# Patch transformer with mixture-of-experts routing, causal attention and retention layers

A Trainium2 kernel in raw Bass, and a series of changes to it. Each change is traced through the code, then its result is given.

The kernel runs as a series of stages over 32 images of 49 tokens, kept as 16 tiles of 98 rows; the stages that work by lanes take four steps, each handling one chunk of two tiles on each of two lanes. The sync engine loads data, the tensor engine does matmuls and transposes into PSUM halves, the scalar engine applies activations and copies, the vector engine does the elementwise work and the norm statistics, and the gpsimd engine computes `rstd`, keeps rows in `H` and issues indirect DMAs. In `route`, gating results become slot numbers, rows of `H` are scattered to `slots_in`, `experts` writes `slots_out`, and the next stage gathers the rows back. Per-lane semaphores order the engines by counts that grow with the step index. Dependent instructions on one engine are mostly ordered by `Chain.link`, which increments a step semaphore and waits for it.

## The inputs

The reference program's inputs, by name, type and shape:

~~~text
x: float32 [32, 3, 112, 112]
L0_tok_conv_w: float32 [192, 3, 16, 16]
L0_tok_conv_b: float32 [192]
L0_tok_pos_table: float32 [1024, 192]
L0_attn_Wq: float32 [192, 192]
L0_attn_Wk: float32 [64, 192]
L0_attn_Wv: float32 [64, 192]
L0_attn_Wo: float32 [192, 64]
L0_ffn_gate_w: float32 [32, 192]
L0_ffn_W1: float32 [32, 192, 512]
L0_ffn_b1: float32 [32, 512]
L0_ffn_W2: float32 [32, 512, 512]
L0_ffn_b2: float32 [32, 512]
L0_ffn_W3: float32 [32, 512, 64]
L0_ffn_b3: float32 [32, 64]
L0_ffn_Wl: float32 [32, 64, 192]
L0_ffn_bl: float32 [32, 192]
L1_attn_W_attn: float32 [192, 576]
L1_attn_b_attn: float32 [576]
L1_attn_W_proj: float32 [192, 192]
L1_attn_b_proj: float32 [192]
L1_ffn_Ws: float32 [192, 9]
L1_ffn_bs: float32 [9]
L1_ffn_W1: float32 [9, 192, 768]
L1_ffn_b1: float32 [9, 768]
L1_ffn_W2: float32 [9, 768, 192]
L1_ffn_b2: float32 [9, 192]
L2_attn_proj_w: float32 [192, 192]
L2_attn_proj_b: float32 [192]
L2_ffn_in_weight: float32 [768, 192]
L2_ffn_in_bias: float32 [768]
L2_ffn_out_weight: float32 [768, 192]
L3_attn_Wq: float32 [192, 768]
L3_attn_Wk: float32 [192, 768]
L3_attn_Wv: float32 [192, 384]
L3_attn_Wg: float32 [192, 384]
L3_attn_Wo: float32 [384, 192]
L3_attn_gn_weight: float32 [384]
L3_attn_gn_bias: float32 [384]
L3_ffn_router_w: float32 [192, 8]
L3_ffn_wi: float32 [8, 192, 768]
L3_ffn_wo: float32 [8, 768, 192]
~~~

## The kernel

This version passes the check below. Parts that the changes do not touch are left out, as marked.

~~~python
from contextlib import ExitStack
import numpy as np
import concourse.bass as bass
from concourse import mybir
F32 = mybir.dt.float32
I32 = mybir.dt.int32
BF16 = mybir.dt.bfloat16
ALU = mybir.AluOpType
ACT = mybir.ActivationFunctionType
AX = mybir.AxisListType.X
ds = bass.ds
B, L = 32, 49
D, DH = 192, 96
TR = 2 * L
NT = B // 2
CT = 2
NCH = NT // CT
CW = CT * TR
CB = CW // L
LANES = range(2)
NSTEP = NCH // 2
NTOK = B * L
PK = 3 * 16 * 16 // 128
SLOT = 128
HEADS, HD = 12, 16
RH, RQK, RV = 6, 128, 64
FF = 768
FM = FF // 128
EPS = 1e-5
NEG = -1.0e30
PSB = 512
HALF = PSB // 2
# ... lines 33 to 35 left out
MOE = {0: (32, 2), 1: (9, 1), 2: (8, 1)}
TMAX = max(max_tiles(*v) for v in MOE.values())
THR = (NTOK + SLOT - 1) // SLOT
def constants():
# ... lines 40 to 53 left out
    c["rank_order"] = np.tile(64.0 - np.arange(32, dtype=np.float32), (TR, 1))
    e = np.arange(32)
    c["exp_order"] = np.stack([SLOT * (e[:, None] < e[None]), 1 * (e[:, None] <= e[None])], 1).astype(np.float32)
    c["fills"] = np.tile(SLOT * np.arange(THR, dtype=np.float32), (32, 1))
# ... lines 58 to 79 left out
def hold(eng, sem, value):
    eng.wait_ge(sem, value)
    eng.nop(nofuse=True)
# ... lines 83 to 85 left out
    def start(self, i, before=0):
        self.n, self.base = 0, i * self.per_pass + before
    def link(self, ins, alone=False):
        self.n += 1
        ins.then_inc(self.sem, 1)
        if alone:
            hold(self.eng, self.sem, self.base + self.n)
        else:
            self.eng.wait_ge(self.sem, self.base + self.n)
    def end(self):
        assert self.n == self.per_pass, f"links per pass: {self.n}, not {self.per_pass}"
def build(nc, d, out):
    top = ExitStack()
    with top:
        def sb(name, shape, dt=F32):
            return top.enter_context(nc.sbuf_tensor(name, shape, dt))
        def dram(name, shape):
            return nc.dram_tensor(name, shape, F32).ap()
        ps = top.enter_context(nc.psum_tensor("ps", [128, 8, PSB], F32))
# ... lines 105 to 158 left out
        NA = NT + 2 * CT
        H = sb("H", [TR, NA, D])
# ... lines 161 to 201 left out
        def half(l, n, rows, cols):
            o = (8 * l + n) * HALF
            return ps_flat[0:rows, o:o + cols]
        def span(l, n, count, rows, cols):
            o = (8 * l + n) * HALF
            return ps_flat[0:rows, o:o + count * HALF].rearrange("p (c n) -> p c n", c=count)[:, :, 0:cols]
        class stage:
# ... lines 209 to 211 left out
            def semaphore(self, name):
                self.sems.append(nc.alloc_semaphore(name))
                return self.sems[-1]
            def block(self):
                return self.stack.enter_context(nc.Block())
# ... lines 217 to 221 left out
        def transpose_chunk(pe, src, l, n):
            for k in range(2):
                for j in range(CT):
                    mm = pe.transpose(half(l, n + k, DH, CW)[:, j * TR:(j + 1) * TR], src[:, j, k * DH:(k + 1) * DH],
                                      ident[0:TR, 0:TR])
            return mm
        def project(pe, xT, w, ncols, out_of, kk=2):
            for j in range(CT):
                for k in range(kk):
                    mm = pe.matmul(out_of(j), xT[:, k, j * TR:(j + 1) * TR], w[:, k, 0:ncols],
                                   start=(k == 0), stop=(k == kk - 1))
            return mm
        def project_wide(pe, l, n, rows, w, m, xT=None):
            for k in range(2):
                mm = pe.matmul(half(l, n, rows, CW), w[:, k, m:m + rows], hT[l][:, k, :], start=(k == 0), stop=(k == 1))
            return mm
        def norm_dve(dve, ch, S, l, i, src=None):
            for j in range(CT):
                ins = dve.bn_stats(stats[l][:, j, :], (src or A1)[l][:, j, :])
            ch.link(ins, alone=True)
            for j in range(CT):
                ins = dve.bn_aggr(mv[l][:, j, :], stats[l][:, j, :])
            ins.then_inc(S["stats_made"], 1)
        def norm_dve_end(dve, S, l, i, src=None, dst=None):
            dve.wait_ge(S["rstd_made"], i + 1)
            for j in range(CT):
                ins = dve.tensor_scalar((dst or A2)[l][:, j, :], (src or A1)[l][:, j, :], mv[l][:, j, 0:1], rstd[l][:, j:j + 1],
                                        ALU.subtract, ALU.mult)
            ins.then_inc(S["normed"], 1)
        def norm_pool(pool, ch, S, l, i):
            hold(pool, S["stats_made"], i + 1)
            ch.link(pool.tensor_scalar(rstd[l][:, :], mv[l][:, :, 1], EPS, None, ALU.add))
            pool.tensor_tensor(rstd[l][:, :], rstd[l][:, :], negh[0:TR, 0:CT], ALU.pow).then_inc(S["rstd_made"], 1)
        def lane_semaphores(ctx, stage_name, names):
            return [{n: ctx.semaphore(f"{stage_name}{l}_{n}") for n in names.split()} for l in LANES]
        def turn_act(act, S, l, n, i):
            act.wait_ge(S["tr_ps"], i + 1)
            act.activation(hT[l][:, :, :], span(l, n, 2, DH, CW), ACT.Copy).then_inc(S["hT_made"], 1)
        def keep(pool, S, l, i, norms):
            hold(pool, S["normed"], norms + 1)
            pool.tensor_copy(H[:, ds((i * 2 + l) * CT, CT), :], A2[l][:, :, :]).then_inc(S["kept"], 1)
        def gather(pool, ch, S, l, chunk, choices):
            ch.link(pool.tensor_copy(find[l][:, :, :], slot_of[:, :, ds(chunk * CT, CT)]), alone=True)
            for k in range(choices):
                for j in range(CT):
                    pool.indirect_dma_start(found[l][:, k, j, :], None, slots_out,
                                            bass.IndirectOffsetOnAxis(find[l][:, k, j:j + 1], 0)).then_inc(S["gathered"], 16)
        def end_gathers(pool, S, choices):
            for l in LANES:
                pool.wait_ge(S[l]["gathered"], (NSTEP + 1) * 16 * choices * CT)
        def combine_pool(pool, S, l, i, choices):
            hold(pool, S["gathered"], (i + 1) * (16 * choices * CT))
            pool.tensor_tensor(A0[l][:, :, :], found[l][:, 0, :, :],
                               bc(coef[:, 0, ds((i * 2 + l) * CT, CT)].unsqueeze(2), [TR, CT, D]),
                               ALU.mult).then_inc(S["first_made"], 1)
        def combine_dve(dve, ch, S, l, i, second):
            tiles = ds((i * 2 + l) * CT, CT)
            dve.wait_ge(S["first_made"], i + 1)
            ch.link(dve.tensor_tensor(A1[l][:, :, :], second, bc(coef[:, 1, tiles].unsqueeze(2), [TR, CT, D]), ALU.mult))
            dve.tensor_tensor(A0[l][:, :, :], A0[l][:, :, :], H[:, tiles, :], ALU.add).then_inc(S["found_used"], 1)
            dve.wait_ge(S["found_used"], i + 1)
            ch.link(dve.tensor_tensor(A1[l][:, :, :], A1[l][:, :, :], A0[l][:, :, :], ALU.add))
        def hidden_pe(pe, S, l, w1):
            for m in range(FM):
                mm = project_wide(pe, l, 2 + m, 128, w1, m * 128)
                if m % 2:
                    mm.then_inc(S["hid_ps"], 1)
        def hidden_act(act, S, l, i, bias):
            for m in range(FM):
                act.wait_ge(S["hid_ps"], i * (FM // 2) + m // 2 + 1)
                ins = act.activation(big[l][:, m * CW:(m + 1) * CW], half(l, 2 + m, 128, CW), ACT.Gelu, bias=bias[:, m:m + 1])
            ins.then_inc(S["hid_made"], 1)
        def mlp_out_pe(pe, S, l, i, w2):
            pe.wait_ge(S["hid_made"], i + 1)
            project(pe, big[l][:, :].rearrange("p (k n) -> p k n", k=FM), w2, D, lambda j: half(l, j, TR, D), FM).then_inc(
                S["mlp_ps"], 1)
        def setup():
            with stage() as ctx:
                sem = ctx.semaphore
                loaded, zeros_set = sem("loaded"), sem("zeros_set")
                dve_step = sem("dve_step")
# ... lines 303 to 309 left out
                def _(sp):
                    for dst, src in loads[:early]:
                        sp.dma_start(dst[:], src).then_inc(loaded, 16)
                    sp.wait_ge(loaded, full)
                @block.tensor
                def _(pe):
                    pe.wait_ge(loaded, full)
                    for k in range(2):
                        mm = pe.matmul(ps[0:TR, 0, 0:TR], tab["ropeT"][:, k, :], tab["ropeT"][:, k, :],
                                       start=(k == 0), stop=(k == 1))
                    mm.then_inc(rope_scores, 1)
                    pe.wait_ge(zeros_set, 1)
                    for k in range(2):
                        mm = pe.matmul(ps[0:TR, 1, 0:D], zeros[0:DH, 0:TR], tab["proj_w"][:, k, :],
                                       start=(k == 0), stop=(k == 1))
                    mm.then_inc(zero_proj, 1)
                    pe.wait_ge(rope_probs, 1)
                    pe.transpose(ps[0:TR, 2, 0:TR], sc[0][0:TR, 0:TR], ident[0:TR, 0:TR]).then_inc(turned, 1)
                @block.scalar
                def _(act):
                    act.wait_ge(shifted, 1)
                    act.activation(sc[0][0:TR, 0:TR], sc[0][0:TR, 0:TR], ACT.Exp).then_inc(exped, 1)
                @block.vector
                def _(dve):
                    ch = Chain(dve, dve_step)
                    dve.memset(common[:, :, :], 0.0).then_inc(zeros_set, 1)
                    dve.memset(H[:, NT:NA, :], 0.0)
                    dve.memset(coef[:, :, NT:NA], 0.0)
                    dve.memset(negh[:, :], -0.5)
                    dve.memset(slot_of[:, :, :], 0)
                    for u in range(2):
                        dve.memset(zT[u][64:65, :], 1.0)
                    dve.wait_ge(loaded, full)
                    dve.tensor_copy(before16[:, :], tab["before"][:, :])
                    dve.tensor_copy(ones16[:, :], tab["ones"][0:TR, 0:TR])
                    s = sc[0][0:TR, 0:TR]
                    dve.wait_ge(rope_scores, 1)
                    ch.link(dve.tensor_tensor(s, ps[0:TR, 0, 0:TR], tab["block_neg"][:, :], ALU.add))
                    ch.link(dve.tensor_reduce(small[0][0:TR, 0:1], s, AX, ALU.max))
                    dve.tensor_scalar(s, s, small[0][0:TR, 0:1], None, ALU.subtract).then_inc(shifted, 1)
                    dve.wait_ge(exped, 1)
                    ch.link(dve.tensor_reduce(small[0][0:TR, 1:2], s, AX, ALU.add))
                    ch.link(dve.reciprocal(small[0][0:TR, 2:3], small[0][0:TR, 1:2]))
                    dve.tensor_scalar(s, s, small[0][0:TR, 2:3], None, ALU.mult).then_inc(rope_probs, 1)
                    ch.link(dve.tensor_tensor(tab["pos"][:, :], tab["pos"][:, :], tab["conv_b"][:, :], ALU.add))
                    dve.wait_ge(zero_proj, 1)
                    dve.tensor_tensor(pbias[:, :], ps[0:TR, 1, 0:D], tab["proj_b"][:, :], ALU.add)
                    dve.wait_ge(turned, 1)
                    dve.tensor_copy(ropeP[:, :], ps[0:TR, 2, 0:TR])
        def embed_and_rope_attention():
            with stage() as ctx:
                S = lane_semaphores(ctx, "a", "patches_in emb_ps h0_made tr_ps hT_made v_ps v_made av_ps av_made o_ps "
                                    "stats_made rstd_made normed kept logits_ps logits_taken")
                dve_step, pool_step, cleared, loaded = map(ctx.semaphore, "a_dve_step a_pool_step a_cleared a_loaded".split())
                block = ctx.block()
                patches = [x[:, :].rearrange("p (k n) -> p k n", k=PK) for x in big]
                v = [x[0:TR, 0:CT * 64].rearrange("p (t n) -> p t n", t=CT) for x in big2]
                av = [x[0:64, 2 * CW:3 * CW] for x in big2]
                @block.sync
                def _(sp):
                    for l in LANES:
                        sp.dma_start(big[l][:, :], d["patches"][l]).then_inc(S[l]["patches_in"], 16)
                    with sp.Fori(1, NSTEP) as i:
                        for l in LANES:
                            hold(sp, S[l]["emb_ps"], i)
                            sp.dma_start(big[l][:, :], d["patches"][ds(i * 2 + l, 1)].rearrange("o p n -> (o p) n")
                                         ).then_inc(S[l]["patches_in"], 16)
                    for dst, src in loads[early:]:
                        sp.dma_start(dst[:], src).then_inc(loaded, 16)
                    sp.wait_ge(loaded, 16 * (len(loads) - early))
                @block.tensor
                def _(pe):
                    with pe.Fori(0, NSTEP) as i:
                        for l in LANES:
                            pe.wait_ge(S[l]["patches_in"], i * 16 + 16)
                            project(pe, patches[l], tab["conv_w"], D, lambda j: half(l, j, TR, D), PK).then_inc(
                                S[l]["emb_ps"], 1)
                        for l in LANES:
                            pe.wait_ge(S[l]["h0_made"], i + 1)
                            transpose_chunk(pe, A0[l], l, 2).then_inc(S[l]["tr_ps"], 1)
                        for l in LANES:
                            pe.wait_ge(S[l]["hT_made"], i * 2 + 1)
                            project(pe, hT[l], tab["wv0"], 64, lambda j: half(l, 4, TR, 128)[:, j * 64:(j + 1) * 64]).then_inc(
                                S[l]["v_ps"], 1)
                        for l in LANES:
                            pe.wait_ge(S[l]["v_made"], i + 1)
                            for j in range(CT):
                                mm = pe.matmul(half(l, 6, 64, CW)[:, j * TR:(j + 1) * TR], v[l][:, j, :], ropeP[:, :],
                                               start=True, stop=True)
                            mm.then_inc(S[l]["av_ps"], 1)
                        for l in LANES:
                            pe.wait_ge(S[l]["av_made"], i + 1)
                            for j in range(CT):
                                mm = pe.matmul(half(l, j, TR, D), av[l][:, j * TR:(j + 1) * TR], tab["wo0"][:, :],
                                               start=True, stop=True)
                            mm.then_inc(S[l]["o_ps"], 1)
                        for l in LANES:
                            pe.wait_ge(S[l]["normed"], i + 1)
                            transpose_chunk(pe, A2[l], l, 2).then_inc(S[l]["tr_ps"], 1)
                        for l in LANES:
                            pe.wait_ge(S[l]["hT_made"], i * 2 + 2)
                            project(pe, hT[l], tab["gate0"], 32, lambda j: half(l, 4, TR, 64)[:, j * 32:(j + 1) * 32]).then_inc(
                                S[l]["logits_ps"], 1)
                @block.scalar
                def _(act):
                    with act.Fori(0, NSTEP) as i:
                        for l in LANES:
                            turn_act(act, S[l], l, 2, i * 2)
                        for l in LANES:
                            act.wait_ge(S[l]["v_ps"], i + 1)
                            act.activation(big2[l][0:TR, 0:CT * 64], half(l, 4, TR, CT * 64), ACT.Copy).then_inc(
                                S[l]["v_made"], 1)
                        for l in LANES:
                            act.wait_ge(S[l]["av_ps"], i + 1)
                            act.activation(av[l], half(l, 6, 64, CW), ACT.Copy).then_inc(S[l]["av_made"], 1)
                        for l in LANES:
                            turn_act(act, S[l], l, 2, i * 2 + 1)
                @block.gpsimd
                def _(pool):
                    slots = [buf.rearrange("(t p n) d -> t p (n d)", p=64, n=16) for buf in (slots_in, slots_out)]
                    parts = slots[0].shape[0] // NSTEP
                    assert parts * NSTEP == slots[0].shape[0]
                    ch = Chain(pool, pool_step, 2)
                    for l in LANES:
                        pool.sem_inc(S[l]["kept"], 1)
                    with pool.Fori(0, NSTEP) as i:
                        ch.start(i)
                        for w in slots:
                            for n in range(parts):
                                pool.dma_start(w[ds(i * parts + n, 1)].rearrange("o p n -> (o p) n"),
                                               common[0:64, 0:NT, :].rearrange("p t n -> p (t n)")).then_inc(cleared, 16)
                        for l in LANES:
                            norm_pool(pool, ch, S[l], l, i)
                        for l in LANES:
                            keep(pool, S[l], l, i, i)
                        ch.end()
                    pool.wait_ge(cleared, 2 * NSTEP * parts * 16)
                @block.vector
                def _(dve):
                    ch = Chain(dve, dve_step, 4)
                    with dve.Fori(0, NSTEP) as i:
                        ch.start(i)
                        for l in LANES:
                            dve.wait_ge(S[l]["emb_ps"], i + 1)
                            dve.tensor_tensor(A0[l][:, :, :], span(l, 0, 2, TR, D),
                                              bc(tab["pos"][:, :].unsqueeze(1), [TR, CT, D]), ALU.add).then_inc(
                                S[l]["h0_made"], 1)
                        for l in LANES:
                            dve.wait_ge(S[l]["o_ps"], i + 1)
                            ch.link(dve.tensor_tensor(A1[l][:, :, :], span(l, 0, 2, TR, D), A0[l][:, :, :], ALU.add))
                            norm_dve(dve, ch, S[l], l, i)
                        for l in LANES:
                            dve.wait_ge(S[l]["kept"], i + 1)
                            norm_dve_end(dve, S[l], l, i)
                        for l in LANES:
                            dve.wait_ge(S[l]["logits_ps"], i + 1)
                            dve.tensor_scalar(logits[:, ds((i * 2 + l) * CT, CT), :],
                                              half(l, 4, TR, 64).rearrange("p (t n) -> p t n", t=CT),
                                              1.0, None, ALU.mult)
                        ch.end()
        def route(r):
            E, K = MOE[r]
            with stage() as ctx:
                sem = lambda n: ctx.semaphore(f"r{r}_{n}")
                dve_step, shifted, exped, masked, ranked, counted, tiles_known, starts_ps, slots_known, scattered = map(
                    sem, ("dve_step shifted exped masked ranked counted tiles_known starts_ps slots_known scattered").split())
                block = ctx.block()
                wide = lambda i: r_wide[i][:, 0:NT * E].rearrange("p (t e) -> p t e", t=NT)
                probs, cand, at_slot = wide(0), wide(1), wide(2)
                hot = [wide(3), wide(4)]
                tiny = lambda i: r_small[0:TR, 512 + i * NT:512 + (i + 1) * NT]
                over_e = lambda x: bc(x.unsqueeze(2), [TR, NT, E])
                order = bc(tab["rank_order"][:, 0:E].unsqueeze(1), [TR, NT, E])
                @block.scalar
                def _(act):
                    act.wait_ge(shifted, 1)
                    act.activation(probs, probs, ACT.Exp).then_inc(exped, 1)
                @block.tensor
                def _(pe):
                    pe.wait_ge(masked, 1)
                    m = lambda j, n=1: mask[:, j * E:(j + n) * E]
                    for j in range(NT):
                        mm = pe.matmul(ps[0:E, 1, 0:1], m(j), ones16[0:TR, 0:1], start=(j == 0), stop=(j == NT - 1))
                    mm.then_inc(counted, 1)
                    pe.matmul(ps[0:TR, 0, 0:NT * E], before16[:, :], m(0, NT), start=True, stop=True)
                    for j in range(NT - 1):
                        mm = pe.matmul(ps[0:TR, 0, (j + 1) * E:NT * E].rearrange("p (t e) -> p t e", e=E),
                                       ones16[0:TR, 0:TR], bc(m(j).unsqueeze(1), [TR, NT - 1 - j, E]),
                                       start=False, stop=True, skip_group_check=True)
                    mm.then_inc(ranked, 1)
                    pe.wait_ge(tiles_known, 1)
                    pe.matmul(ps[0:TR, 2, 0:2 * E].rearrange("p (a e) -> p a e", a=2), r_small[0:E, 0:TR],
                              tab["exp_order"][0:E, :, 0:E], start=True, stop=True).then_inc(starts_ps, 1)
                @block.gpsimd
                def _(pool):
                    for k in range(K):
                        pool.wait_ge(slots_known, k + 1)
                        for t in range(NT):
                            pool.indirect_dma_start(slots_in, bass.IndirectOffsetOnAxis(slot_of[:, k, t:t + 1], 0),
                                                    H[:, t, :], None).then_inc(scattered, 16)
                    pool.wait_ge(scattered, 16 * K * NT)
                @block.vector
                def _(dve):
                    ch = Chain(dve, dve_step)
                    ch.link(dve.tensor_reduce(tiny(0), logits[:, :, 0:E], AX, ALU.max))
                    dve.tensor_tensor(probs, logits[:, :, 0:E], over_e(tiny(0)), ALU.subtract).then_inc(shifted, 1)
                    dve.wait_ge(exped, 1)
                    ch.link(dve.tensor_reduce(tiny(1), probs, AX, ALU.add))
                    ch.link(dve.reciprocal(tiny(2), tiny(1)))
# ... lines 519 to 526 left out
                            ch.link(dve.scalar_tensor_tensor(probs, hot[k], -2.0, probs, ALU.mult, ALU.add))
                    mask3 = mask[:, 0:NT * E].rearrange("p (t e) -> p t e", t=NT)
                    if K == 2:
                        dve.tensor_tensor(mask3, hot[0], hot[1], ALU.add).then_inc(masked, 1)
                    else:
                        dve.tensor_copy(mask3, hot[0]).then_inc(masked, 1)
                    dve.wait_ge(counted, 1)
                    fill = r_small[0:E, 256:256 + THR]
                    ch.link(dve.tensor_scalar(fill, tab["fills"][0:E, :], ps[0:E, 1, 0:1], None, ALU.is_lt))
                    ch.link(dve.tensor_reduce(r_small[0:E, 300:301], fill, AX, ALU.add))
                    dve.tensor_scalar(r_small[0:E, 0:TR], tab["ones"][0:E, 0:TR], r_small[0:E, 300:301], None,
                                      ALU.mult).then_inc(tiles_known, 1)
                    if r == 0:
                        ch.link(dve.tensor_tensor(tiny(0), coef[:, 0, 0:NT], coef[:, 1, 0:NT], ALU.add))
                        ch.link(dve.tensor_scalar(tiny(1), tiny(0), 1e-20, None, ALU.add))
                        ch.link(dve.reciprocal(tiny(2), tiny(1)))
                        ch.link(dve.tensor_tensor(coef[:, :, 0:NT], coef[:, :, 0:NT],
                                                  bc(tiny(2).unsqueeze(1), [TR, 2, NT]), ALU.mult))
# ... lines 545 to 548 left out
                        ch.link(dve.tensor_scalar(tiny(1), coef[:, 0, 0:NT], -1.0, 1.0, ALU.mult, ALU.add))
                        ch.link(dve.tensor_tensor(tiny(0), tiny(0), is0, ALU.mult))
                        ch.link(dve.tensor_scalar(tiny(2), is0, -1.0, 1.0, ALU.mult, ALU.add))
                        ch.link(dve.tensor_tensor(tiny(1), tiny(1), tiny(2), ALU.mult))
                        ch.link(dve.tensor_tensor(coef[:, 0, 0:NT], coef[:, 0, 0:NT], tiny(2), ALU.mult))
                        ch.link(dve.tensor_tensor(coef[:, 1, 0:NT], tiny(0), tiny(1), ALU.add))
                    dve.wait_ge(starts_ps, 1)
                    starts = r_small[0:TR, 320:320 + 2 * E]
                    ch.link(dve.tensor_copy(starts, ps[0:TR, 2, 0:2 * E]))
                    dve.wait_ge(ranked, 1)
                    ch.link(dve.tensor_tensor(at_slot, ps[0:TR, 0, 0:NT * E].rearrange("p (t e) -> p t e", t=NT),
                                              bc(starts[:, 0:E].unsqueeze(1), [TR, NT, E]), ALU.add))
                    for k in range(K):
                        ch.link(dve.tensor_tensor(cand, hot[k], at_slot, ALU.mult))
                        ch.link(dve.tensor_reduce(tiny(3), cand, AX, ALU.add))
                        ch.link(dve.tensor_copy(slot_of[:, k, 0:NT], tiny(3)))
                        dve.sem_inc(slots_known, 1)
                    T = max_tiles(E, K)
# ... lines 567 to 577 left out
        def experts(r):
            E, K = MOE[r]
            T = max_tiles(E, K)
            M1 = 4 if r == 0 else FM
            HM = M1 * 128
            with stage() as ctx:
                sem = lambda n: ctx.semaphore(f"e{r}_{n}")
# ... lines 585 to 594 left out
                def _(sp):
# ... lines 596 to 601 left out
                    def load_x(t, u):
                        sp.dma_start(xin[u][:, :], slots_in[ds(t * SLOT, SLOT), :]).then_inc(x_in[u], 16)
                        sp.dma_start(wA[u][0:DH, 0:2 * HM], piece(f"e{r}_a", t)).then_inc(wa_in[u], 16)
                        if r < 2:
# ... lines 606 to 725 left out
                def _(dve):
                    n = steps(dve)
                    dve.sem_inc(y_made, 2)
                    with dve.Fori(0, n) as i:
                        for u in range(2):
                            t = i * 2 + u
                            if r == 0:
                                dve.wait_ge(wc_in[u], i * 16 + 16)
                                dve.wait_ge(z_ps, t + 3)
                                dve.tensor_scalar(zT[u][0:64, :], ps[0:64, 6 + u, 0:SLOT], wC[u][0:64, D:D + 1], None,
                                                  ALU.add).then_inc(z_made, 1)
                            dve.wait_ge(y_left, t + 1)
                            dve.wait_ge(y_ps, t + 3)
                            dve.tensor_scalar(yo[u][:, :], ps[:, 6 + u, 256:256 + D], 1.0, None,
                                              ALU.mult).then_inc(y_made, 1)
                @block.gpsimd
                def _(pool):
                    n = steps(pool)
                    pool.sem_inc(y_left, 2)
                    with pool.Fori(0, n) as i:
                        for u in range(2):
                            t = i * 2 + u
                            hold(pool, y_made, t + 3)
                            pool.dma_start(slots_out[ds(t * SLOT, SLOT), :], yo[u][:, :]).then_inc(y_out[u], 16)
                            hold(pool, y_out[u], i * 16 + 16)
                            pool.sem_inc(y_left, 1)
        def causal_attention():
            with stage() as ctx:
                S = lane_semaphores(ctx, "b", "gathered found_used first_made stats_made rstd_made normed kept tr_ps hT_made "
# ... lines 755 to 877 left out
                def _(pool):
                    ch = Chain(pool, pool_step, 2 * (1 + 2))
                    ahead = Chain(pool, pool_step)
                    for l in LANES:
                        gather(pool, ahead, S[l], l, l, 2)
                    for l in LANES:
                        combine_pool(pool, S[l], l, 0, 2)
                    for l in LANES:
                        norm_pool(pool, ahead, S[l], l, 0)
                    with pool.Fori(0, NSTEP) as i:
                        ch.start(i, ahead.n)
                        for l in LANES:
                            hold(pool, S[l]["found_used"], i + 1)
                            gather(pool, ch, S[l], l, i * 2 + 2 + l, 2)
                        for l, j in tiles:
                            hold(pool, S[l]["max_made"], i * CT + j + 1)
                            x = by_head(scores[l])
                            pool.tensor_tensor(x, x, bc(maxes[l].unsqueeze(2), [TR, HEADS, TR]),
                                               ALU.subtract).then_inc(S[l]["centered"], 1)
                        for l in LANES:
                            norm_pool(pool, ch, S[l], l, i * 2 + 1)
                        for l in LANES:
                            combine_pool(pool, S[l], l, i + 1, 2)
                            keep(pool, S[l], l, i, i * 2 + 1)
                        for l in LANES:
                            norm_pool(pool, ch, S[l], l, i * 2 + 2)
                        ch.end()
# ... lines 905 to 984 left out
        def ffn_and_retention():
            with stage() as ctx:
                S = lane_semaphores(ctx, "c", "gathered x_used stats_made rstd_made normed kept tr_ps hT_made "
# ... lines 988 to 1000 left out
                NG = 3 * CB
# ... lines 1002 to 1005 left out
                X = [f[:, 0, :, :] for f in found]
# ... lines 1007 to 1083 left out
                def _(act):
                    with act.Fori(0, NSTEP) as i:
                        for l in LANES:
                            turn_act(act, S[l], l, 0, i * 3)
                        for l in LANES:
                            hidden_act(act, S[l], l, i, tab["bffn1"])
                        for l in LANES:
                            turn_act(act, S[l], l, 0, i * 3 + 1)
                            act.wait_ge(S[l]["g_ps"], i + 1)
                            for g in range(3):
                                ins = act.activation(gate[l][:, g, :], half(l, (6, 7, 0)[g], 128, CW), ACT.Silu)
                            ins.then_inc(S[l]["g_made"], 1)
                            act.wait_ge(S[l]["v_ps"], i + 1)
                            act.activation(v[l], ps[0:TR, 4 * l + 1:4 * l + 3, 0:RH * RV], ACT.Copy).then_inc(S[l]["v_made"], 1)
                        for l in LANES:
                            act.wait_ge(S[l]["centered"], i + 1)
                            act.activation(sq[l], og[l].rearrange("p g n -> p (g n)"), ACT.Square).then_inc(S[l]["squared"], 1)
                        for l in LANES:
                            turn_act(act, S[l], l, 0, i * 3 + 2)
# ... lines 1103 to 1136 left out
                def _(dve):
                    def rotate(i, l, h):
# ... lines 1139 to 1143 left out
                        for p, o in ((0, 64), (64, 0)):
                            ins = dve.tensor_tensor(imgs(t[o:o + 64]), imgs(x[p:p + 64]),
                                                    bc(tab["sin_qk"][p:p + 64, :, :].unsqueeze(2), [64, 2, CB, L]), ALU.mult)
                        ins.then_inc(S[l]["qk_taken"], 1)
                    def weigh(i, l, h):
                        dve.wait_ge(S[l]["s_ps"], i * RH + h + 1)
                        dve.tensor_tensor(probs(l, h), half(l, 5, TR, CW).rearrange("p (t n) -> p t n", t=CT),
                                          bc(tab["decayT"][:, h, :].unsqueeze(1), [TR, CT, TR]),
                                          ALU.mult).then_inc(S[l]["p_made"], 1)
                    def first_norm(chain, l, i, n):
                        tiles = ds((i * 2 + l) * CT, CT)
                        weight = lambda k: bc(coef[:, k, tiles].unsqueeze(2), [TR, CT, D])
                        dve.wait_ge(S[l]["gathered"], (i + 1) * (16 * CT))
                        dve.tensor_tensor(X[l], X[l], weight(0), ALU.mult)
                        chain.link(dve.tensor_tensor(other[l], common[:, tiles, :], weight(1), ALU.mult))
# ... lines 1159 to 1161 left out
                    def second_norm(chain, l, n):
                        norm_dve_end(dve, S[l], l, n - 1, src=X, dst=X)
                        dve.wait_ge(S[l]["normed"], n)
                        chain.link(dve.tensor_tensor(X[l], X[l], bc(pbias[:, :].unsqueeze(1), [TR, CT, D]), ALU.add))
                        norm_dve(dve, chain, S[l], l, n, src=X)
# ... lines 1167 to 1175 left out
                    with dve.Fori(0, NSTEP) as i:
                        ch.start(i, ahead.n)
                        for l in LANES:
                            dve.wait_ge(S[l]["mlp_ps"], i + 1)
                            dve.tensor_tensor(A1[l][:, :, :], span(l, 0, 2, TR, D), X[l], ALU.add).then_inc(S[l]["x_used"], 1)
                            dve.wait_ge(S[l]["x_used"], i + 1)
                            norm_dve(dve, ch, S[l], l, i * 4 + 2)
# ... lines 1183 to 1188 left out
                        for h in range(RH + 1):
                            if h < RH:
                                for l in LANES:
                                    rotate(i, l, h)
                            if h > 0:
                                for l in LANES:
                                    weigh(i, l, h - 1)
                            for l in LANES:
                                if h == 1:
                                    norm_dve_end(dve, S[l], l, i * 4 + 4, src=X, dst=X)
                        for l in LANES:
                            dve.wait_ge(S[l]["pv_ps"], i + 1)
                            dve.tensor_reduce(gstat(l, 0), o_ps[l], AX, ALU.add).then_inc(S[l]["sums_made"], 1)
                        for l in LANES:
                            dve.wait_ge(S[l]["mean_ps"], i + 1)
                            ch.link(dve.tensor_copy(gstat(l, 0), half(l, 0, 128, NG)))
                            dve.tensor_tensor(og4[l], o_ps[l], by_image(gstat(l, 0)), ALU.subtract).then_inc(S[l]["centered"], 1)
                        for l in LANES:
                            dve.wait_ge(S[l]["squared"], i + 1)
                            dve.tensor_reduce(gstat(l, 1), sq[l].rearrange("p (g n) -> p g n", n=L), AX, ALU.add).then_inc(
                                S[l]["sq_made"], 1)
                        for l in LANES:
                            dve.wait_ge(S[l]["var_ps"], i + 1)
                            dve.tensor_scalar(gstat(l, 1), half(l, 0, 128, NG), EPS, None, ALU.add).then_inc(
                                S[l]["var_made"], 1)
                        for l in LANES:
                            dve.wait_ge(S[l]["gstd_made"], i + 1)
                            ch.link(dve.tensor_tensor(gstat(l, 0).rearrange("p (g b) -> p g b", g=3),
                                                      gstat(l, 1).rearrange("p (g b) -> p g b", g=3),
                                                      bc(tab["gnw"][:, :].unsqueeze(2), [128, 3, CB]), ALU.mult))
                            ch.link(dve.tensor_tensor(og4[l], og4[l], by_image(gstat(l, 0)), ALU.mult))
                            for g in range(3):
                                ins = dve.scalar_tensor_tensor(og[l][:, g, :], og[l][:, g, :], tab["gnb"][:, g:g + 1],
                                                               gate[l][:, g, :], ALU.add, ALU.mult)
                            ins.then_inc(S[l]["gated"], 1)
                        for l in LANES:
                            dve.wait_ge(S[l]["o_ps"], i + 1)
                            ch.link(dve.tensor_tensor(A0[l][:, :, :], span(l, 6, 2, TR, D), A2[l][:, :, :], ALU.add))
                            norm_dve(dve, ch, S[l], l, i * 4 + 5, src=A0)
                            norm_dve_end(dve, S[l], l, i * 4 + 5, src=A0)
                        for l in LANES:
                            dve.wait_ge(S[l]["logits_ps"], i + 1)
                            dve.tensor_scalar(logits[:, ds((i * 2 + l) * CT, CT), 0:8],
                                              half(l, 2, TR, 16).rearrange("p (t n) -> p t n", t=CT), 1.0, None,
                                              ALU.mult).then_inc(S[l]["logits_taken"], 1)
                        ch.end()
        def last_norm():
            with stage() as ctx:
                S = lane_semaphores(ctx, "d", "gathered found_used stats_made rstd_made normed stored")
                dve_step, pool_step = map(ctx.semaphore, "d_dve_step d_pool_step".split())
                block = ctx.block()
                rows = out.rearrange("(t p) n -> p t n", p=TR)
                @block.sync
                def _(sp):
                    for l in LANES:
                        sp.sem_inc(S[l]["stored"], 16)
                    with sp.Fori(0, NSTEP) as i:
                        for l in LANES:
                            hold(sp, S[l]["normed"], i + 1)
                            sp.dma_start(rows[:, ds((i * 2 + l) * CT, CT), :], A2[l][:, :, :]).then_inc(S[l]["stored"], 16)
                    for l in LANES:
                        sp.wait_ge(S[l]["stored"], NSTEP * 16 + 16)
                @block.gpsimd
                def _(pool):
                    ch = Chain(pool, pool_step, 4)
                    for l in LANES:
                        gather(pool, ch, S[l], l, l, 1)
                    with pool.Fori(0, NSTEP) as i:
                        ch.start(i, len(LANES))
                        for l in LANES:
                            hold(pool, S[l]["found_used"], i + 1)
                            gather(pool, ch, S[l], l, i * 2 + 2 + l, 1)
                        for l in LANES:
                            norm_pool(pool, ch, S[l], l, i)
                        ch.end()
                    end_gathers(pool, S, 1)
                @block.vector
                def _(dve):
                    ch = Chain(dve, dve_step, 4)
                    with dve.Fori(0, NSTEP) as i:
                        ch.start(i)
                        for l in LANES:
                            tiles = ds((i * 2 + l) * CT, CT)
                            dve.wait_ge(S[l]["gathered"], (i + 1) * (16 * CT))
                            dve.tensor_tensor(A1[l][:, :, :], found[l][:, 0, :, :],
                                              bc(coef[:, 0, tiles].unsqueeze(2), [TR, CT, D]), ALU.mult).then_inc(
                                S[l]["found_used"], 1)
                            dve.wait_ge(S[l]["found_used"], i + 1)
                            ch.link(dve.tensor_tensor(A1[l][:, :, :], A1[l][:, :, :], H[:, tiles, :], ALU.add))
                            norm_dve(dve, ch, S[l], l, i)
                        for l in LANES:
                            dve.wait_ge(S[l]["stored"], i * 16 + 16)
                            norm_dve_end(dve, S[l], l, i)
                        for l in LANES:
                            dve.wait_ge(S[l]["normed"], i + 1)
                        ch.end()
        setup()
# ... lines 1286 to 1299 left out
def lay_out(i):
    d = dict(constants())
    rep = lambda v: np.tile(np.asarray(v)[None], (TR, 1))
# ... lines 1303 to 1350 left out
def kernel(**inputs):
# ... lines 1352 to 1355 left out
    d = {k: nc.dram_tensor(k, v.shape, mybir.dt.from_np(v.dtype), kind="ExternalInput").ap()
         for k, v in arrays.items()}
    out = nc.dram_tensor("out", [NTOK, D], F32, kind="ExternalOutput").ap()
# ... lines 1359 to 1362 left out
~~~

## The check

Each version is built for the chip and then run in the instruction-level simulator with its race detector on. The run must end, and the outputs must be finite and agree with the reference within bounds. A version can fail by a data race (a PSUM bank conflict among them), a semaphore race, a deadlock, NaN or inf, wrong values, a read of memory that it has not written, or a refusal by the build. The simulator fills memory that was never written with NaN and refuses most reads of bytes that still belong to an earlier tile.

## Change 1, to the kernel above

~~~diff
--- before.py
+++ after.py
@@ -502,8 +502,8 @@
                               tab["exp_order"][0:E, :, 0:E], start=True, stop=True).then_inc(starts_ps, 1)
                 @block.gpsimd
                 def _(pool):
+                    pool.wait_ge(slots_known, K)
                     for k in range(K):
-                        pool.wait_ge(slots_known, k + 1)
                         for t in range(NT):
                             pool.indirect_dma_start(slots_in, bass.IndirectOffsetOnAxis(slot_of[:, k, t:t + 1], 0),
                                                     H[:, t, :], None).then_inc(scattered, 16)
@@ -530,12 +530,6 @@
                         dve.tensor_tensor(mask3, hot[0], hot[1], ALU.add).then_inc(masked, 1)
                     else:
                         dve.tensor_copy(mask3, hot[0]).then_inc(masked, 1)
-                    dve.wait_ge(counted, 1)
-                    fill = r_small[0:E, 256:256 + THR]
-                    ch.link(dve.tensor_scalar(fill, tab["fills"][0:E, :], ps[0:E, 1, 0:1], None, ALU.is_lt))
-                    ch.link(dve.tensor_reduce(r_small[0:E, 300:301], fill, AX, ALU.add))
-                    dve.tensor_scalar(r_small[0:E, 0:TR], tab["ones"][0:E, 0:TR], r_small[0:E, 300:301], None,
-                                      ALU.mult).then_inc(tiles_known, 1)
                     if r == 0:
                         ch.link(dve.tensor_tensor(tiny(0), coef[:, 0, 0:NT], coef[:, 1, 0:NT], ALU.add))
                         ch.link(dve.tensor_scalar(tiny(1), tiny(0), 1e-20, None, ALU.add))
@@ -552,6 +546,12 @@
                         ch.link(dve.tensor_tensor(tiny(1), tiny(1), tiny(2), ALU.mult))
                         ch.link(dve.tensor_tensor(coef[:, 0, 0:NT], coef[:, 0, 0:NT], tiny(2), ALU.mult))
                         ch.link(dve.tensor_tensor(coef[:, 1, 0:NT], tiny(0), tiny(1), ALU.add))
+                    dve.wait_ge(ranked, 1)
+                    fill = r_small[0:E, 256:256 + THR]
+                    ch.link(dve.tensor_scalar(fill, tab["fills"][0:E, :], ps[0:E, 1, 0:1], None, ALU.is_lt))
+                    ch.link(dve.tensor_reduce(r_small[0:E, 300:301], fill, AX, ALU.add))
+                    dve.tensor_scalar(r_small[0:E, 0:TR], tab["ones"][0:E, 0:TR], r_small[0:E, 300:301], None,
+                                      ALU.mult).then_inc(tiles_known, 1)
                     dve.wait_ge(starts_ps, 1)
                     starts = r_small[0:TR, 320:320 + 2 * E]
                     ch.link(dve.tensor_copy(starts, ps[0:TR, 2, 0:2 * E]))
~~~

The change moves the computation of the tile counts in `route` behind the `coef` arithmetic, has it wait on `ranked` instead of `counted`, and makes the scatters wait once for `slots_known` to reach `K`. Two things are to be checked: whether `ranked` also covers the count in `ps[0:E, 1, 0:1]`, and whether the waits on `ranked`, `tiles_known`, `starts_ps` and `slots_known` form no cycle.

On the tensor engine the 16 count matmuls into `ps[0:E, 1, 0:1]` are issued first. The 16 rank matmuls into bank 0 follow, and the last of them carries `mm.then_inc(ranked, 1)`. The Trainium skill's TensorE page states that matmuls start and complete in program order. A value of 1 in `ranked` therefore also says that the count is finished. The only later matmul of the block writes bank 2, so the `ALU.is_lt` instruction reads a settled bank 1.

The tensor engine waits for `masked`, adds to `ranked`, waits for `tiles_known`, then adds to `starts_ps`. The vector engine adds to `masked`, does the `coef` arithmetic, waits for `ranked`, adds to `tiles_known`, waits for `starts_ps`, and then adds 1 to `slots_known` in each of its `K` rounds. Every one of these waits names an increment that stands earlier in this chain.

The gpsimd engine waits for the total, `K`, which is 2 for `r == 0` and 1 otherwise. Each `sem_inc` follows a linked `tensor_copy` into `slot_of[:, k, 0:NT]`, so the indices of all rounds are written before the first scatter.

Verdict: it passes the check.

Result: the version passed the check.

## Change 2, on top of change 1

~~~diff
--- before.py
+++ after.py
@@ -277,6 +277,9 @@
         def combine_dve(dve, ch, S, l, i, second):
             tiles = ds((i * 2 + l) * CT, CT)
             dve.wait_ge(S["first_made"], i + 1)
+            if second is None:
+                ch.link(dve.tensor_tensor(A1[l][:, :, :], A0[l][:, :, :], H[:, tiles, :], ALU.add))
+                return
             ch.link(dve.tensor_tensor(A1[l][:, :, :], second, bc(coef[:, 1, tiles].unsqueeze(2), [TR, CT, D]), ALU.mult))
             dve.tensor_tensor(A0[l][:, :, :], A0[l][:, :, :], H[:, tiles, :], ALU.add).then_inc(S["found_used"], 1)
             dve.wait_ge(S["found_used"], i + 1)
@@ -471,8 +474,8 @@
             E, K = MOE[r]
             with stage() as ctx:
                 sem = lambda n: ctx.semaphore(f"r{r}_{n}")
-                dve_step, shifted, exped, masked, ranked, counted, tiles_known, starts_ps, slots_known, scattered = map(
-                    sem, ("dve_step shifted exped masked ranked counted tiles_known starts_ps slots_known scattered").split())
+                dve_step, shifted, exped, masked, ranked, tiles_known, starts_ps, slots_known, scattered = map(
+                    sem, ("dve_step shifted exped masked ranked tiles_known starts_ps slots_known scattered").split())
                 block = ctx.block()
                 wide = lambda i: r_wide[i][:, 0:NT * E].rearrange("p (t e) -> p t e", t=NT)
                 probs, cand, at_slot = wide(0), wide(1), wide(2)
@@ -488,14 +491,13 @@
                 def _(pe):
                     pe.wait_ge(masked, 1)
                     m = lambda j, n=1: mask[:, j * E:(j + n) * E]
-                    for j in range(NT):
-                        mm = pe.matmul(ps[0:E, 1, 0:1], m(j), ones16[0:TR, 0:1], start=(j == 0), stop=(j == NT - 1))
-                    mm.then_inc(counted, 1)
                     pe.matmul(ps[0:TR, 0, 0:NT * E], before16[:, :], m(0, NT), start=True, stop=True)
                     for j in range(NT - 1):
                         mm = pe.matmul(ps[0:TR, 0, (j + 1) * E:NT * E].rearrange("p (t e) -> p t e", e=E),
                                        ones16[0:TR, 0:TR], bc(m(j).unsqueeze(1), [TR, NT - 1 - j, E]),
                                        start=False, stop=True, skip_group_check=True)
+                    for j in range(NT):
+                        mm = pe.matmul(ps[0:E, 1, 0:1], m(j), ones16[0:TR, 0:1], start=(j == 0), stop=(j == NT - 1))
                     mm.then_inc(ranked, 1)
                     pe.wait_ge(tiles_known, 1)
                     pe.matmul(ps[0:TR, 2, 0:2 * E].rearrange("p (a e) -> p a e", a=2), r_small[0:E, 0:TR],
@@ -555,7 +557,6 @@
                     dve.wait_ge(starts_ps, 1)
                     starts = r_small[0:TR, 320:320 + 2 * E]
                     ch.link(dve.tensor_copy(starts, ps[0:TR, 2, 0:2 * E]))
-                    dve.wait_ge(ranked, 1)
                     ch.link(dve.tensor_tensor(at_slot, ps[0:TR, 0, 0:NT * E].rearrange("p (t e) -> p t e", t=NT),
                                               bc(starts[:, 0:E].unsqueeze(1), [TR, NT, E]), ALU.add))
                     for k in range(K):
@@ -1234,7 +1235,7 @@
                         ch.end()
         def last_norm():
             with stage() as ctx:
-                S = lane_semaphores(ctx, "d", "gathered found_used stats_made rstd_made normed stored")
+                S = lane_semaphores(ctx, "d", "gathered found_used first_made stats_made rstd_made normed stored")
                 dve_step, pool_step = map(ctx.semaphore, "d_dve_step d_pool_step".split())
                 block = ctx.block()
                 rows = out.rearrange("(t p) n -> p t n", p=TR)
@@ -1256,7 +1257,9 @@
                     with pool.Fori(0, NSTEP) as i:
                         ch.start(i, len(LANES))
                         for l in LANES:
-                            hold(pool, S[l]["found_used"], i + 1)
+                            combine_pool(pool, S[l], l, i, 1)
+                        for l in LANES:
+                            hold(pool, S[l]["first_made"], i + 1)
                             gather(pool, ch, S[l], l, i * 2 + 2 + l, 1)
                         for l in LANES:
                             norm_pool(pool, ch, S[l], l, i)
@@ -1268,13 +1271,7 @@
                     with dve.Fori(0, NSTEP) as i:
                         ch.start(i)
                         for l in LANES:
-                            tiles = ds((i * 2 + l) * CT, CT)
-                            dve.wait_ge(S[l]["gathered"], (i + 1) * (16 * CT))
-                            dve.tensor_tensor(A1[l][:, :, :], found[l][:, 0, :, :],
-                                              bc(coef[:, 0, tiles].unsqueeze(2), [TR, CT, D]), ALU.mult).then_inc(
-                                S[l]["found_used"], 1)
-                            dve.wait_ge(S[l]["found_used"], i + 1)
-                            ch.link(dve.tensor_tensor(A1[l][:, :, :], A1[l][:, :, :], H[:, tiles, :], ALU.add))
+                            combine_dve(dve, ch, S[l], l, i, None)
                             norm_dve(dve, ch, S[l], l, i)
                         for l in LANES:
                             dve.wait_ge(S[l]["stored"], i * 16 + 16)
~~~

The change drops `counted`, issues the count matmuls after the rank matmuls, and moves the weighting of the gathered rows in `last_norm` to `combine_pool`. Two things are to be checked: whether the one wait on `ranked` covers the reads of both `ps` bank 0 and bank 1, and whether `combine_pool` overwrites `A0[l]` only after `combine_dve` has read it for the previous pass.

The tensor engine now issues 16 rank matmuls into bank 0, then 16 count matmuls into bank 1, and `mm.then_inc(ranked, 1)` sits on the last count matmul. By the Trainium skill's TensorE page matmuls complete in program order, so that increment follows all 32. The vector engine waits for `ranked` before the `ALU.is_lt` read of bank 1. The read of bank 0 for `at_slot` stands later on the same engine, behind that wait. The count's `start=(j == 0)` clears written-bits in bank 1 only, so the ranks stay intact.

In `last_norm`, `combine_pool` writes `A0[l]` and adds to `first_made`; `combine_dve` waits for `i + 1` and reads `A0[l]` in a linked instruction. `norm_dve` then links `bn_stats`, and only the later `bn_aggr` adds to `stats_made`. Before pass `i + 1`, the gpsimd engine has held on `stats_made` at `i + 1` for both lanes in `norm_pool`. The read of `A0[l]` is finished by then. Each chain still makes four links per pass: two from gathers and two from `norm_pool`, or two from `combine_dve` and two from `norm_dve`.

Verdict: it passes the check.

Result: the version passed the check.

## Change 3, on top of change 2

~~~diff
--- before.py
+++ after.py
@@ -365,28 +365,31 @@
                                     "stats_made rstd_made normed kept logits_ps logits_taken")
                 dve_step, pool_step, cleared, loaded = map(ctx.semaphore, "a_dve_step a_pool_step a_cleared a_loaded".split())
                 block = ctx.block()
-                patches = [x[:, :].rearrange("p (k n) -> p k n", k=PK) for x in big]
+                place = lambda l, odd: (big, sc)[odd][l][:, :]
+                patches = lambda l, odd: place(l, odd).rearrange("p (k n) -> p k n", k=PK)
                 v = [x[0:TR, 0:CT * 64].rearrange("p (t n) -> p t n", t=CT) for x in big2]
                 av = [x[0:64, 2 * CW:3 * CW] for x in big2]
                 @block.sync
                 def _(sp):
-                    for l in LANES:
-                        sp.dma_start(big[l][:, :], d["patches"][l]).then_inc(S[l]["patches_in"], 16)
-                    with sp.Fori(1, NSTEP) as i:
-                        for l in LANES:
-                            hold(sp, S[l]["emb_ps"], i)
-                            sp.dma_start(big[l][:, :], d["patches"][ds(i * 2 + l, 1)].rearrange("o p n -> (o p) n")
-                                         ).then_inc(S[l]["patches_in"], 16)
+                    for n in range(2 * len(LANES)):
+                        sp.dma_start(place(n % 2, n // 2), d["patches"][n]).then_inc(S[n % 2]["patches_in"], 16)
+                    with sp.Fori(1, NSTEP // 2) as k:
+                        for n in range(2):
+                            for l in LANES:
+                                hold(sp, S[l]["emb_ps"], k * 2 + n - 1)
+                                sp.dma_start(place(l, n), d["patches"][ds(k * 4 + n * 2 + l, 1)].rearrange(
+                                    "o p n -> (o p) n")).then_inc(S[l]["patches_in"], 16)
                     for dst, src in loads[early:]:
                         sp.dma_start(dst[:], src).then_inc(loaded, 16)
                     sp.wait_ge(loaded, 16 * (len(loads) - early))
                 @block.tensor
                 def _(pe):
-                    with pe.Fori(0, NSTEP) as i:
+                    def embed_pe(i, odd):
                         for l in LANES:
                             pe.wait_ge(S[l]["patches_in"], i * 16 + 16)
-                            project(pe, patches[l], tab["conv_w"], D, lambda j: half(l, j, TR, D), PK).then_inc(
+                            project(pe, patches(l, odd), tab["conv_w"], D, lambda j: half(l, j, TR, D), PK).then_inc(
                                 S[l]["emb_ps"], 1)
+                    def step(i, odd, last=False):
                         for l in LANES:
                             pe.wait_ge(S[l]["h0_made"], i + 1)
                             transpose_chunk(pe, A0[l], l, 2).then_inc(S[l]["tr_ps"], 1)
@@ -406,6 +409,10 @@
                                 mm = pe.matmul(half(l, j, TR, D), av[l][:, j * TR:(j + 1) * TR], tab["wo0"][:, :],
                                                start=True, stop=True)
                             mm.then_inc(S[l]["o_ps"], 1)
+                        if not last:
+                            for l in LANES:
+                                pe.wait_ge(S[l]["stats_made"], i + 1)
+                            embed_pe(i + 1, 1 - odd)
                         for l in LANES:
                             pe.wait_ge(S[l]["normed"], i + 1)
                             transpose_chunk(pe, A2[l], l, 2).then_inc(S[l]["tr_ps"], 1)
@@ -413,6 +420,12 @@
                             pe.wait_ge(S[l]["hT_made"], i * 2 + 2)
                             project(pe, hT[l], tab["gate0"], 32, lambda j: half(l, 4, TR, 64)[:, j * 32:(j + 1) * 32]).then_inc(
                                 S[l]["logits_ps"], 1)
+                    embed_pe(0, 0)
+                    with pe.Fori(0, NSTEP // 2 - 1) as k:
+                        step(k * 2, 0)
+                        step(k * 2 + 1, 1)
+                    step(NSTEP - 2, 0)
+                    step(NSTEP - 1, 1, last=True)
                 @block.scalar
                 def _(act):
                     with act.Fori(0, NSTEP) as i:
~~~

The change loads patches alternately into `big` and `sc`, and runs the embedding of the next step before the transposes of `A2`. Two things are to be checked: whether `patches_in` at `i * 16 + 16` means that the buffer read at step `i` has fully landed, and whether `embed_pe` overwrites `half(l, j, TR, D)` only after the vector engine has read the attention output there.

`for n in range(2 * len(LANES))` issues four loads with no wait between them. For lane 0, n = 0 fills `big[0]` and n = 2 fills `sc[0]`, and both add 16 to `S[0]["patches_in"]`. `embed_pe(0, 0)` waits for 16 there and then reads `big[0]`. The Trainium skill's DMA page states that a DMA's engines finish independently, each adding its own share, and that two DMAs in flight on one semaphore can fill a count together. Twelve increments from the load of `big[0]` and four from the load of `sc[0]` make 16 while part of `big[0]` is still on its way. The wait does not say which load it has seen.

After `o_ps`, the vector engine reads `span(l, 0, 2, TR, D)` in a linked instruction, links `bn_stats`, and only then issues the `bn_aggr` that adds to `stats_made`. The tensor engine waits for `stats_made` at `i + 1` on both lanes before `embed_pe`, so the accumulators there are free.

What breaks is the first wait on `patches_in`: the embedding matmuls of step 0 can read bytes of `big[0]` that have not landed.

Verdict: it fails with a semaphore race.

Result: the version failed with a semaphore race.

~~~text
SemaphoreRace: PE (I-201) waits for semaphore $100 a0_patches_in >= 16, which can be met by SP (I-141) (incremented it to 16) and also by SP (I-143) (incremented it to 32): on hardware the wait may pass after either.
~~~

## Change 4, on top of change 2

~~~diff
--- before.py
+++ after.py
@@ -1194,9 +1194,6 @@
                             if h > 0:
                                 for l in LANES:
                                     weigh(i, l, h - 1)
-                            for l in LANES:
-                                if h == 1:
-                                    norm_dve_end(dve, S[l], l, i * 4 + 4, src=X, dst=X)
                         for l in LANES:
                             dve.wait_ge(S[l]["pv_ps"], i + 1)
                             dve.tensor_reduce(gstat(l, 0), o_ps[l], AX, ALU.add).then_inc(S[l]["sums_made"], 1)
@@ -1214,24 +1211,22 @@
                                 S[l]["var_made"], 1)
                         for l in LANES:
                             dve.wait_ge(S[l]["gstd_made"], i + 1)
-                            ch.link(dve.tensor_tensor(gstat(l, 0).rearrange("p (g b) -> p g b", g=3),
-                                                      gstat(l, 1).rearrange("p (g b) -> p g b", g=3),
-                                                      bc(tab["gnw"][:, :].unsqueeze(2), [128, 3, CB]), ALU.mult))
-                            ch.link(dve.tensor_tensor(og4[l], og4[l], by_image(gstat(l, 0)), ALU.mult))
+                            ch.link(dve.tensor_tensor(og4[l], og4[l], by_image(gstat(l, 1)), ALU.mult))
                             for g in range(3):
-                                ins = dve.scalar_tensor_tensor(og[l][:, g, :], og[l][:, g, :], tab["gnb"][:, g:g + 1],
-                                                               gate[l][:, g, :], ALU.add, ALU.mult)
-                            ins.then_inc(S[l]["gated"], 1)
+                                ins = dve.tensor_scalar(og[l][:, g, :], og[l][:, g, :], tab["gnw"][:, g:g + 1],
+                                                        tab["gnb"][:, g:g + 1], ALU.mult, ALU.add)
+                            ch.link(ins)
+                            dve.tensor_tensor(og[l], og[l], gate[l], ALU.mult).then_inc(S[l]["gated"], 1)
                         for l in LANES:
                             dve.wait_ge(S[l]["o_ps"], i + 1)
-                            ch.link(dve.tensor_tensor(A0[l][:, :, :], span(l, 6, 2, TR, D), A2[l][:, :, :], ALU.add))
-                            norm_dve(dve, ch, S[l], l, i * 4 + 5, src=A0)
-                            norm_dve_end(dve, S[l], l, i * 4 + 5, src=A0)
+                            ch.link(dve.tensor_tensor(A1[l][:, :, :], span(l, 6, 2, TR, D), A2[l][:, :, :], ALU.add))
+                            norm_dve(dve, ch, S[l], l, i * 4 + 3)
+                        for l in LANES:
+                            norm_dve_end(dve, S[l], l, i * 4 + 3)
                         for l in LANES:
                             dve.wait_ge(S[l]["logits_ps"], i + 1)
                             dve.tensor_scalar(logits[:, ds((i * 2 + l) * CT, CT), 0:8],
-                                              half(l, 2, TR, 16).rearrange("p (t n) -> p t n", t=CT), 1.0, None,
-                                              ALU.mult).then_inc(S[l]["logits_taken"], 1)
+                                              half(l, 2, TR, 16).rearrange("p (t n) -> p t n", t=CT), 1.0, None, ALU.mult)
                         ch.end()
         def last_norm():
             with stage() as ctx:
~~~

The change removes the `norm_dve_end` on `X` from the head loop, applies `gnw` and `gnb` in one `tensor_scalar`, moves the last norm to `A1` with index `i * 4 + 3`, and drops the `logits_taken` increment. Two things are to be checked: whether the `rstd_made` and `normed` counts match the norms each pass makes, and whether no remaining wait needs `logits_taken`.

`norm_dve` never uses its index; each call adds one to `stats_made`. The diff takes out one call, `norm_dve(dve, ch, S[l], l, i * 4 + 5, src=A0)`, and puts one in, so the last norm of a pass is still number `i * 4 + 5`, and the next pass opens with `i * 4 + 6`. The `ALU.pow` for it is increment `i * 4 + 6` of `rstd_made`. `norm_dve_end(dve, S[l], l, i * 4 + 3)` waits for `i * 4 + 4`.

In the first pass the wait asks for 4 where 6 is needed. It passes on a norm made two earlier, while gpsimd has yet to finish `rstd[0]`, and the `tensor_scalar` from `A1[0]` into `A2[0]` reads `rstd[0]` unordered with that write.

Deleting the `norm_dve_end` on `X` also removes one `normed` increment per pass while the indices still advance by four. No printed wait on `normed` stands between the deleted call and this read. `logits_taken` was raised by the read of `half(l, 2, TR, 16)`, which also stands behind both `norm_dve_end` calls, so the unordered read of `rstd[0]` is met first.

Verdict: it fails with a data race.

Result: the version failed with a data race.

~~~text
RaceCondition: Single-core race (core 0)
READ(rstd0) without proper synchronization with prior op WRITE(rstd0) which is Pool instruction #322, but this READ is only synchronized with Pool instructions through #320.
Prior Instruction I-3532 :  PL TensorTensor wait:S[c_pool_step]>=R[Pool_tmp_3529] out=[dt.float32@rstd0_set:[[2, 98], [1, 2]]] in=[dt.float32@rstd0_set:[[2, 98], [1, 2]], dt.float32@negh_set:[[32, 98], [1, 2]]] op=AluOpType.pow  update:S[c0_rstd_made]++1
[cut]
~~~
